# A change to a kernel

A Trainium2 kernel in raw Bass. Each change is traced through the code before it is run; then its result is given, and at the end why.

## The inputs

From the reference program:

~~~python
kernel_name = 'mk_perceiver_d1_seqx_r4_3c84a5'
~~~

The reference program's inputs, by name, type and shape:

~~~text
x: float32 [1, 128, 256]
ctx_1024: float32 [1, 12544, 256]
L0_xattn_Wq: float32 [256, 256]
L0_xattn_bq: float32 [256]
L0_xattn_Wk: float32 [256, 256]
L0_xattn_bk: float32 [256]
L0_xattn_Wv: float32 [256, 256]
L0_xattn_bv: float32 [256]
L0_xattn_Wo: float32 [256, 256]
L0_xattn_bo: float32 [256]
L0_attn_wg_w: float32 [256, 256]
L0_attn_wg_b: float32 [256]
L0_attn_wq_w: float32 [256, 256]
L0_attn_wq_b: float32 [256]
L0_attn_wk_w: float32 [256, 256]
L0_attn_wk_b: float32 [256]
L0_attn_wv_w: float32 [256, 256]
L0_attn_wv_b: float32 [256]
L0_attn_out_w: float32 [256, 256]
L0_attn_out_b: float32 [256]
L0_ffn_attn_norm_w: float32 [256]
L0_ffn_ffn_norm_w: float32 [256]
L0_ffn_wq: float32 [256, 256]
L0_ffn_wk: float32 [256, 256]
L0_ffn_wv: float32 [256, 256]
L0_ffn_wo: float32 [256, 256]
L0_ffn_router_w: float32 [256, 8]
L0_ffn_w1: float32 [8, 256, 512]
L0_ffn_w3: float32 [8, 256, 512]
L0_ffn_w2: float32 [8, 512, 256]
L0_ffn_freqs_cis: float32 [512, 16]
~~~

## The kernel

This version passes the check below. Parts that the changes do not touch are left out, as marked.

~~~python
from contextlib import ExitStack
import concourse.bass as bass
from concourse import mybir
F32 = mybir.dt.float32
F32R = mybir.dt.float32r
I32 = mybir.dt.int32
ALU = mybir.AluOpType
ACT = mybir.ActivationFunctionType
AX_X = mybir.AxisListType.X
P = 128
D = 256
DC = D // P
H = 16
HD = D // H
VW = HD + 1
PAIRS = H // 2
KEYS = 12544
SK = 256
NS = KEYS // SK
BS = 4
NB = (NS + BS - 1) // BS
LAG = BS + 1
LAST = NS - 1 + LAG
RING = 7
VRING = 8
CRING = 4
GROUPS = 4
GH = H // GROUPS
PROBS = 12
EXPERTS = 8
INNER = 512
IC = INNER // P
SCALE = 0.25
MASKED = -4.0e9
EPS_LN, EPS_RMS, EPS_Z = 1e-5, 1e-6, 1e-6
WEIGHTS = ["xq", "xk", "xv", "xo", "aq", "ak", "av", "ag", "ao", "fq", "fk", "fv", "fo"]
BIASES = ["bxq", "bxv", "bxo", "baq", "bak", "bav", "bag", "bao", "anw", "fnw"]
C_ID, C_BM, C_CA, C_HM, C_LT = 0, 128, 256, 384, 392
C_SEL = C_LT + EXPERTS * EXPERTS
C_N = C_SEL + GH * VW
def block_of(n):
    return n // BS
def first_step(b):
    return b * BS
def last_step(b):
    return min(b * BS + BS, NS) - 1
COUNTING = [
    "ch_ready",
    "cl_ready",
    "k_done",
    "kh_ready",
    "kl_ready",
    "kt_load0",
    "kt_load1",
    "v_done",
    "val_ready",
    "mx_done",
    "mx_read",
    "curmax_ready",
    "mparts_ready",
    "bmax_ready",
    "mt_done",
    "mt_read",
    "max_rows",
    "sc_done",
    "exp_ready",
    "pv_done",
    "part_ready",
    "pool_kt",
    "pool_qmat",
]
ONCE = [
    "pool_setup", "dve_ident", "dve_pvzero", "act_wkvh", "dve_wkvl", "dve_vbias",
    "dve_xn", "pe_xnT", "dve_xnT", "pe_q", "dve_qparts", "pe_qT", "dve_q0", "act_q0",
    "dve_dmax", "act_bw", "pe_partT", "dve_partT_read",
    "dve_att", "pe_attT", "dve_attT", "pe_xo",
    "dve_a_xn", "pe_a_xnT", "dve_a_xnT", "pe_a_proj", "dve_a_neg", "dve_a_vg", "act_a_exp", "dve_a_qkv",
    "pe_a_qT", "pe_a_kv", "dve_a_kvr", "pe_a_num", "dve_a_out", "pe_a_outT", "dve_a_outT", "pe_a_o",
    "dve_c_xn", "pe_c_xnT", "dve_c_xnT", "pe_c_proj", "dve_c_qk", "pe_c_qkT", "dve_c_kbd",
    "pe_c_scores", "dve_c_masked", "dve_c_max", "dve_c_sub", "act_c_qT", "act_c_exp", "pe_c_pT", "dve_c_pT", "act_c_pT", "pe_c_pv",
    "dve_c_oT", "pe_c_o", "dve_c_att", "pe_c_attT", "dve_c_attT", "pe_c_proj_o",
    "dve_m_t", "dve_m_root", "pe_m_tT", "dve_m_tT", "dve_m_tparts", "act_m_high", "pool_m_low", "dve_m_low", "pe_m_logits", "dve_m_sub", "act_m_exp", "dve_m_w",
    "pe_m_h1", "pe_m_h3", "act_m_sig", "dve_m_g", "pe_m_gT", "act_m_gT", "pe_m_down", "pe_m_all",
    "dve_fin",
]
LOADS = ["ld_x", "ld_const", "ld_q", "ld_k", "ld_v", "ld_ctx0", "ld_ctx1", "ld_ctx2", "ld_ctx3", "ld_small", "ld_tail",
         "ld_experts0", "ld_experts1", "ld_experts2", "ld_experts3", "experts_loaded", "stored"]
def perceiver_layer(nc, dr, out):
    ctx = ExitStack()
    with ctx:
        def sb(name, shape, dt=F32):
            return ctx.enter_context(nc.sbuf_tensor(name, shape, dt))
        S = {n: ctx.enter_context(nc.semaphore(n)) for n in COUNTING + ONCE + LOADS + ["dve_chain"]}
        x = sb("x_in", [P, D])
        router = sb("router", [P, DC, EXPERTS])
        bias = sb("bias", [P, len(BIASES), D])
        kbias = sb("kbias", [P, 2])
        const = sb("const", [P, C_N])
        freqs = sb("freqs", [P, HD])
        ident_r = sb("ident_r", [P, P], F32R)
        ones = sb("ones", [P, 1])
        bmax = sb("bmax", [P, NB, H])
        small = sb("small", [P, 512])
        merged_t = sb("merged", [P, H * VW])
        m_scale = sb("m_scale", [P, 1])
        xn = sb("xn", [P, D])
        xnT = sb("xnT", [P, DC, P])
        stepmax = sb("stepmax", [P, BS, H])
        curmax = sb("curmax", [P, H])
        maxparts = sb("maxparts", [P, 8, 2, PAIRS], F32R)
        maxT = sb("maxT", [32, P], F32R)
        ARENA = 187 * 1024 - 128
        arena_start = (nc.sbuf_base + 31) // 32 * 32
        arena_end = arena_start + ARENA
        sb("arena", [P, ARENA // 4])
        at = [arena_start]
        def place(name, shape, dt=F32):
            size = 4
            for n in shape[1:]:
                size *= n
            h = nc.alloc_sbuf_tensor_at(name, shape, dt, offset=at[0])
            at[0] += (size + 31) // 32 * 32
            assert at[0] <= arena_end, (name, at[0] - arena_end)
            return h
        kT = place("kT", [P, RING, PAIRS, SK], F32R)
        val = place("val", [P, VRING, 2, H, VW])
        qmat = [place(f"qmat{i}", [P, PAIRS, 2, P], F32R) for i in range(2)]
        qM = place("qM", [P, PAIRS, 2, P], F32R)
        probs_start = at[0]
        probs = [place(f"probs{i}", [P, GH, P]) for i in range(PROBS)]
        tail_start = at[0]
        ctxT = [place(f"ctxT{i}", [P, DC, SK]) for i in range(CRING)]
        cparts = [place(f"cparts{i}", [P, 2, DC, SK], F32R) for i in range(2)]
        wk = place("wk", [P, 2, DC, D], F32R)
        wv = place("wv", [P, 2, DC, D], F32R)
        temps_start = at[0]
        vbias = place("vbias", [P, 2, D])
        kst = [place(f"kst{i}", [P, 2, 2 * SK], F32R) for i in range(2)]
        parts = place("parts", [P, NB, GROUPS * P])
        parts_start = temps_start + 8 * D + 2 * 4096
        at[0] = parts_start
        w = {n: place("w_" + n, [P, DC, D]) for n in ("xk", "xv", "xq")}
        qparts = place("qparts", [P, PAIRS, 2, 4, HD], F32R)
        qnat = place("qnat", [P, D])
        at[0] = tail_start
        for n in WEIGHTS[3:]:
            w[n] = place("w_" + n, [P, DC, D])
        assert at[0] <= temps_start
        at[0] = arena_start
        weights_start = at[0]
        w13 = [place(n, [P, EXPERTS, DC, INNER]) for n in ("w1", "w3")]
# ... lines 152 to 164 left out
        kbd = place("kbd", [P, DC, H // DC, P])
        oT = place("oT", [P, GROUPS, P])
        vaug = place("vaug", [P, H, VW])
        kvr = place("kvr", [P, DC, P + H // DC])
        x1, x2, xl, hres = (place(n, [P, D]) for n in ("x1", "x2", "xl", "hres"))
# ... lines 170 to 172 left out
        B = [ctx.enter_context(nc.psum_tensor(f"bank{i}", [P, 512], F32)) for i in range(8)]
        k_bank, v_bank, mx_bank, sc_bank, pv_bank = B[0], B[1], B[2:4], B[4:7], B[7]
        ident = const[:, C_ID:C_ID + P]
        def bv(first, n=1):
            i = BIASES.index(first)
            return bias[:, i:i + n, :]
        def per_head(v, n):
            return v.unsqueeze(2).broadcast_to([v.shape[0], v.shape[1], n])
        def over_heads(v, n):
            return v.unsqueeze(1).broadcast_to([v.shape[0], n, v.shape[1]])
        block = ctx.enter_context(nc.Block())
        @block.sync
        def _(sp):
            def weight(name):
                return w[name][:, :, :], dr["w_" + name].rearrange("(c p) n -> p c n", p=P)
            def ctx_load(n):
                if n >= CRING:
                    sp.wait_ge(S["cl_ready"], n - CRING + 1)
                sp.dma_start(ctxT[n % CRING][:, :, :], dr["ctxT"][n]).then_inc(S[f"ld_ctx{n % CRING}"], 16)
            def keys_place(n):
                sp.wait_ge(S["kl_ready"], n + 1)
                sp.wait_ge(S["pool_kt"], min(n + 1, RING))
                if n >= RING:
                    sp.wait_ge(S["sc_done"], 8 * (n - RING) + 8)
                for a in range(2):
                    for seg, part in enumerate((0, 1, 0)):
                        row = 64 * a + HD * seg
                        sp.dma_start(kT[row:row + HD, n % RING, :, :].bitcast(F32).rearrange("d (i t) k -> d i (t k)", t=2),
                                     kst[n % 2][64 * a:64 * a + 64, part, :].bitcast(F32)
                                     ).then_inc(S[f"kt_load{n % 2}"], 16)
            def max_rows(b):
                sp.wait_ge(S["mt_read"], b + 1)
                sp.wait_ge(S["pool_qmat"], min(b, 1) + 1)
                if b >= 2:
                    sp.wait_ge(S["sc_done"], 8 * last_step(b - 2) + 8)
                for a in range(2):
                    row = 64 * a + 3 * HD
                    sp.dma_start(qmat[b % 2][row:row + 2, :, a, :].bitcast(F32),
                                 maxT[2 * PAIRS * a:2 * PAIRS * (a + 1), :].bitcast(F32)
                                 ).then_inc(S["max_rows"], 16)
# ... lines 213 to 224 left out
            for t in range(-2, NS + 1):
# ... lines 226 to 236 left out
                if t == NS - 2:
                    sp.wait_ge(S["v_done"], 2 * NS)
                    for name in WEIGHTS[3:]:
                        sp.dma_start(*weight(name)).then_inc(S["ld_tail"], 16)
            sp.wait_ge(S["pv_done"], 2 * NS)
            for e in range(0, EXPERTS, 2):
                for big, name in zip(w13, ("w1", "w3")):
# ... lines 244 to 257 left out
        def _(pool):
            def context_low(n):
                pool.wait_ge(S["ch_ready"], n + 1)
                pool.tensor_tensor(cparts[n % 2][:, 1, :, :], ctxT[n % CRING][:, :, :],
                                   cparts[n % 2][:, 0, :, :].bitcast(F32), ALU.subtract
                                   ).then_inc(S["cl_ready"], 1)
            def key_ones(r):
                pool.memset(kT[:, r, :, :].bitcast(F32), 1.0).then_inc(S["pool_kt"], 1)
            def queries(b):
                if b == 0:
                    pool.wait_ge(S["dve_q0"], 1)
                    pool.wait_ge(S["act_q0"], 1)
                pool.tensor_copy(qmat[b][:, :, :, :], qM[:, :, :, :]).then_inc(S["pool_qmat"], 1)
# ... lines 271 to 273 left out
            pool.memset(qM[:, :, :, :].bitcast(F32), 0.0)
            pool.memset(val[:, :, :, :, HD:VW], 1.0).then_inc(S["pool_setup"], 1)
            key_ones(0)
            context_low(0)
            key_ones(1)
            for t in range(-2, NS):
                if t + 3 < NS:
                    context_low(t + 3)
                if 2 <= t + 4 < RING:
# ... lines 283 to 285 left out
            for e in range(2):
                for which in range(2):
                    pool.wait_ge(S["act_m_high"], 2 * e + which + 1)
                    for c in range(DC):
                        last = pool.tensor_tensor(low13[which][:, e, c, :], w13[which][:, e, c, :],
                                                  high13[:, e, which, c, :].bitcast(F32), ALU.subtract)
                    last.then_inc(S["pool_m_low"], 1)
        @block.scalar
        def _(act):
            def context_high(n):
                act.wait_ge(S[f"ld_ctx{n % CRING}"], 16 * (n // CRING) + 16)
                if n >= 2:
                    act.wait_ge(S["v_done"], 2 * (n - 2) + 2)
                act.activation(cparts[n % 2][:, 0, :, :], ctxT[n % CRING][:, :, :], ACT.Copy
                               ).then_inc(S["ch_ready"], 1)
            def keys_high(n):
                act.wait_ge(S["k_done"], n + 1)
                if n >= 2:
                    act.wait_ge(S[f"kt_load{n % 2}"], 96 * (n // 2))
                for t in range(2):
                    last = act.activation(kst[n % 2][:, 0, t * SK:(t + 1) * SK], k_bank[:, t * SK:(t + 1) * SK],
                                          ACT.Identity, bias=kbias[:, t:t + 1])
                last.then_inc(S["kh_ready"], 1)
            def exponential(n, q):
                k = 8 * n + q
                act.wait_ge(S["sc_done"], k + 1)
                if k >= PROBS:
                    act.wait_ge(S["pv_done"], (k - PROBS) // GROUPS + 1)
                act.activation(probs[k % PROBS][:, :, :], sc_bank[k % 3][:, :].rearrange("p (h q) -> p h q", q=P),
                               ACT.Exp).then_inc(S["exp_ready"], 1)
            def part_out(b):
                act.wait_ge(S["pv_done"], 2 * last_step(b) + 2)
                act.activation(parts[:, b, :], pv_bank[:, :], ACT.Copy).then_inc(S["part_ready"], 1)
            act.wait_ge(S["ld_k"], 32)
            act.activation(wk[:, 0, :, :], w["xk"][:, :, :], ACT.Copy).then_inc(S["act_wkvh"], 1)
            context_high(0)
            act.wait_ge(S["ld_v"], 16)
            act.activation(wv[:, 0, :, :], w["xv"][:, :, :], ACT.Copy).then_inc(S["act_wkvh"], 1)
            for t in range(-2, LAST + 2):
                for q in range(8):
                    n = t - LAG
                    if 0 <= n < NS:
                        exponential(n, q)
                    if q == 1 and t + 3 < NS:
                        context_high(t + 3)
                    if q == 2:
                        for b in range(NB):
                            if n - 1 == last_step(b):
                                part_out(b)
                    if q == 4 and t + 2 < NS:
                        keys_high(t + 2)
                    if t == -2 and q == 5:
                        act.wait_ge(S["pool_setup"], 1)
                        act.wait_ge(S["pe_qT"], 2)
                        for a in range(2):
                            rows = slice(64 * a, 64 * a + 64)
                            last = act.activation(qM[rows, PAIRS // 2:PAIRS, a, :],
                                                  mx_bank[1][rows, :].rearrange("p (h q) -> p h q", q=P), ACT.Copy)
                        last.then_inc(S["act_q0"], 1)
                    if t == NS + 1 and q == 2:
                        act.wait_ge(S["dve_dmax"], 1)
                        act.activation(bmax[:, :, :], bmax[:, :, :], ACT.Exp).then_inc(S["act_bw"], 1)
            act.wait_ge(S["dve_a_neg"], 1)
            act.activation(tc[:, :], tc[:, :], ACT.Exp).then_inc(S["act_a_exp"], 1)
            act.wait_ge(S["dve_a_vg"], 1)
            act.activation(tb[:, D:2 * D], tb[:, D:2 * D], ACT.Exp, scale=-1.0).then_inc(S["act_a_exp"], 1)
            act.wait_ge(S["pe_c_qkT"], 2)
            act.activation(xnT[:, :, :], B[5][:, 0:D].rearrange("p (c n) -> p c n", n=P), ACT.Copy
                           ).then_inc(S["act_c_qT"], 1)
            for g in range(GROUPS):
                act.wait_ge(S["dve_c_sub"], g + 1)
                for h in range(GH * g, GH * (g + 1)):
                    last = act.activation(sm[:, h, :], sm[:, h, :], ACT.Exp, scale=SCALE,
                                          bias=small[:, 48 + h:49 + h])
                last.then_inc(S["act_c_exp"], 1)
            for g in (1, 3):
                act.wait_ge(S["pe_c_pT"], g + 1)
                act.activation(pT[:, GH * g:GH * (g + 1), :],
                               B[g][:, :].rearrange("p (h q) -> p h q", q=P), ACT.Copy).then_inc(S["act_c_pT"], 1)
            def highs(e, i):
                for which in range(2):
                    for c in range(DC):
                        last = act.activation(high13[:, i, which, c, :], w13[which][:, e, c, :], ACT.Copy)
                    last.then_inc(S["act_m_high"], 1)
            act.wait_ge(S["experts_loaded"], 1)
            highs(0, 0)
            highs(1, 1)
            act.wait_ge(S["dve_m_sub"], 1)
            act.activation(small[:, 8:16], small[:, 8:16], ACT.Exp).then_inc(S["act_m_exp"], 1)
            act.wait_ge(S["dve_m_root"], 1)
            def sigmoid(e, i):
                act.wait_ge(S["pe_m_h1"], e + 1)
                if not isinstance(e, int) or e >= 2:
                    act.wait_ge(S["dve_m_g"], e - 1)
                act.activation(sig[i], B[i][:, :], ACT.Sigmoid, scale=m_scale[:, :]).then_inc(S["act_m_sig"], 1)
            def gated_out(e, i, loaded=None):
                if loaded is not None:
                    act.wait_ge(S["experts_loaded"], loaded)
                act.wait_ge(S["pe_m_gT"], e + 1)
                if not isinstance(e, int) or e >= 2:
                    act.wait_ge(S["pe_m_down"], e - 1)
                act.activation(gT[i], B[4 + i][:, :], ACT.Copy).then_inc(S["act_m_gT"], 1)
            sig = [sm[:, 4 * i:4 * i + 4, :].rearrange("p a b -> p (a b)") for i in range(2)]
            gT = [pT[:, 4 * i:4 * i + 4, :].rearrange("p a b -> p (a b)") for i in range(2)]
# ... lines 390 to 405 left out
        def _(pe):
            def transpose_d(src, bank, done):
                for c in range(DC):
                    last = pe.transpose(bank[:, c * P:(c + 1) * P], src[:, c * P:(c + 1) * P], ident)
                last.then_inc(S[done], 1)
            def project(srcT, names, bank):
                for i, name in enumerate(names):
                    for c in range(DC):
                        last = pe.matmul(bank[:, i * D:(i + 1) * D], srcT[:, c, :], w[name][:, c, :],
                                         start=(c == 0), stop=(c == DC - 1))
                return last
            products = [(pw, pc, c) for pw, pc in ((0, 0), (1, 0), (0, 1)) for c in range(DC)]
            def keys(n, t, half):
                if (t, half) == (0, 0):
                    pe.wait_ge(S["cl_ready"], n + 1)
                    if n == 1:
                        pe.wait_ge(S["kl_ready"], 1)
                for i in range(3 * half, 3 * half + 3):
                    pw, pc, c = products[i]
                    last = pe.matmul(k_bank[:, t * SK:(t + 1) * SK], wk[:, pw, c, t * P:(t + 1) * P], cparts[n % 2][:, pc, c, :],
                                     start=(i == 0), stop=(i == 5))
                if (t, half) == (1, 1):
                    last.then_inc(S["k_done"], 1)
            def values(n, j, half):
                if (j, half) == (0, 0) and n >= 1:
                    turned = [b for b in range(NB) if last_step(b) == n - 3]
                    if turned:
                        pe.wait_ge(S["mt_read"], turned[0] + 1)
                    else:
                        pe.wait_ge(S["val_ready"], n)
# ... lines 436 to 441 left out
            def keys_placed(n):
                pe.wait_ge(S[f"kt_load{n % 2}"], 96 * (n // 2) + 96)
            def max_scores(n, p):
                m = 8 * n + p
                if m >= 2:
                    pe.wait_ge(S["mx_read"], m - 1)
                for a in range(2):
                    if p == 0 and a == 1 and 0 < n + 2 < NS:
                        pe.wait_ge(S["kl_ready"], n + 2)
                    last = pe.matmul(mx_bank[p % 2][:, a * SK:(a + 1) * SK], qM[:, p, a, :], kT[:, n % RING, p, :],
                                     start=True, stop=True)
                last.then_inc(S["mx_done"], 1)
            def turn_max(b):
                pe.wait_ge(S["mparts_ready"], 2 * b + 2)
                pe.wait_ge(S["val_ready"], min(last_step(b) + 3, NS))
                pe.transpose(v_bank[:, 0:P].bitcast(F32R), maxparts[:, :, :, :].rearrange("q a s p -> q (a s p)"),
                             ident_r[:, :]).then_inc(S["mt_done"], 1)
            def scores(n, q):
                k, b, j, g = 8 * n + q, block_of(n), q // GROUPS, q % GROUPS
                if n == first_step(b) and q == 0:
                    pe.wait_ge(S["max_rows"], 32 * (b + 1))
                if k >= 3:
                    pe.wait_ge(S["exp_ready"], k - 2)
                for i in range(2):
                    p = 2 * g + i
                    if q == 0 and i == 1 and n + LAG < NS:
                        keys_placed(n + LAG)
                    last = pe.matmul(sc_bank[k % 3][:, i * 2 * P:(i + 1) * 2 * P], kT[:, n % RING, p, j * P:(j + 1) * P],
                                     qmat[b % 2][:, p, :, :], start=True, stop=True)
                last.then_inc(S["sc_done"], 1)
            def weighted_values(n, j):
                b, ch = block_of(n), 2 * n + j
                first, last_chunk = ch == 2 * first_step(b), ch == 2 * last_step(b) + 1
                if first and b > 0:
                    pe.wait_ge(S["part_ready"], b)
                if ch == 0:
                    pe.wait_ge(S["dve_pvzero"], 1)
                for g in range(GROUPS):
                    pe.wait_ge(S["exp_ready"], GROUPS * ch + g + 1)
                    for r in range(GH):
                        last = pe.matmul(pv_bank[32 * r:32 * r + VW, g * P:(g + 1) * P], val[:, n % VRING, j, GH * g + r, :],
                                         probs[(GROUPS * ch + g) % PROBS][:, r, :], start=(first and g == 0), stop=last_chunk,
                                         skip_group_check=True)
                last.then_inc(S["pv_done"], 1)
            def keep_busy(n):
                for _ in range(n):
                    pe.matmul(B[6][:, 0:P], ident, ident, start=True, stop=True)
            def turn_part(b):
                pe.wait_ge(S["part_ready"], b + 1)
                if b == 0:
                    pe.wait_ge(S["kl_ready"], NS)
                if b == 1:
                    pe.wait_ge(S["mt_read"], NB)
                if b >= 2:
                    pe.wait_ge(S["dve_partT_read"], b - 1)
                for g in range(GROUPS):
                    last = pe.matmul(B[b % 2][:, g * GH * VW:(g + 1) * GH * VW], parts[:, b, g * P:(g + 1) * P],
                                     const[:, C_SEL:C_SEL + GH * VW], start=True, stop=True)
                last.then_inc(S["pe_partT"], 1)
            pe.wait_ge(S["ld_const"], 16)
            pe.wait_ge(S["dve_xn"], 1)
            transpose_d(xn, B[4], "pe_xnT")
            pe.wait_ge(S["dve_wkvl"], 1)
            for t in range(2):
                for half in range(2):
                    keys(0, t, half)
            pe.wait_ge(S["dve_xnT"], 1)
            pe.wait_ge(S["ld_q"], 32)
            project(xnT, ["xq"], B[5]).then_inc(S["pe_q"], 1)
# ... lines 511 to 530 left out
            for t in range(LAST + 2):
                n = t - LAG
                for q in range(8):
                    if q == 0 and n < 0:
                        keys_placed(t)
                    if 0 <= n < NS:
                        scores(n, q)
                    if t < NS:
                        max_scores(t, q)
                    if q == 2:
                        for b in range(NB):
                            if t == last_step(b) + 1:
                                turn_max(b)
                    if t + 2 < NS:
                        if q < 4:
                            keys(t + 2, q // 2, q % 2)
                        else:
                            values(t + 2, (q - 4) // 2, q % 2)
                    if q == 1 and 0 <= n - 1:
                        weighted_values(n - 1, 0)
                        weighted_values(n - 1, 1)
                    if t > NS and q % 4 == 3 and 2 * (t - NS - 1) + q // 4 < NB - 3:
                        turn_part(2 * (t - NS - 1) + q // 4)
            for b in range(NB - 3, NB):
                turn_part(b)
            keep_busy(8)
            pe.wait_ge(S["dve_att"], 1)
            transpose_d(xn, B[0], "pe_attT")
            keep_busy(3)
            pe.wait_ge(S["dve_attT"], 1)
            pe.wait_ge(S["ld_tail"], 16 * (len(WEIGHTS) - 3))
            pe.wait_ge(S["ld_small"], 48)
            project(xnT, ["xo"], B[1]).then_inc(S["pe_xo"], 1)
            keep_busy(6)
            pe.wait_ge(S["dve_a_xn"], 1)
            transpose_d(xn, B[0], "pe_a_xnT")
            keep_busy(3)
# ... lines 568 to 661 left out
            def turn(e, i):
                pe.wait_ge(S["dve_m_g"], e + 1)
                if not isinstance(e, int) or e >= 2:
                    pe.wait_ge(S["act_m_gT"], e - 1)
                for k in range(IC):
                    last = pe.transpose(B[4 + i][:, k * P:(k + 1) * P], sm[:, 8 + 4 * i + k, :], ident)
                last.then_inc(S["pe_m_gT"], 1)
            def down(e, i, first, final):
                pe.wait_ge(S["act_m_gT"], e + 1)
                for k in range(IC):
                    last = pe.matmul(B[6][:, 0:D], pT[:, 4 * i + k, :], w2[:, e, k, :],
                                     start=(first and k == 0), stop=(final and k == IC - 1))
                last.then_inc(S["pe_m_down"], 1)
                if final:
                    return last
# ... lines 677 to 693 left out
        def _(dve):
            links = [0]
            def link(ins):
                links[0] += 1
                ins.then_inc(S["dve_chain"], 1)
                dve.wait_ge(S["dve_chain"], links[0])
            def root_guess(v, y):
                link(dve.tensor_scalar(y.bitcast(I32), v.bitcast(I32), -0.5, float(0x5F3759DF), ALU.mult, ALU.add))
            def root_steps(minus_half_v, y, tmp):
                for _ in range(3):
                    link(dve.tensor_scalar(tmp, y, y, minus_half_v, ALU.mult, ALU.mult))
                    link(dve.tensor_scalar(y, tmp, 1.5, y, ALU.add, ALU.mult))
            def moments(src):
                link(dve.bn_stats(small[:, 0:6], src))
                link(dve.bn_aggr(small[:, 6:8], small[:, 0:6]))
# ... lines 709 to 712 left out
            def variance():
                dve.tensor_scalar(ln_half, var, EPS_LN, -0.5, ALU.add, ALU.mult)
                link(dve.tensor_scalar(ln_var, var, EPS_LN, None, ALU.add))
            def layernorm(dst, src):
                moments(src)
                variance()
                root_guess(ln_var, ln_root)
                root_steps(ln_half, ln_root, ln_tmp)
                return dve.tensor_scalar(dst, src, mean, ln_root, ALU.subtract, ALU.mult)
            def turned(dst, bank, pe_signal, signal):
                dve.wait_ge(S[pe_signal], 1)
                dve.tensor_copy(dst[:, :, :], bank[:, 0:D].rearrange("p (c n) -> p c n", n=P)).then_inc(S[signal], 1)
            def keys_low(n):
                dve.wait_ge(S["kh_ready"], n + 1)
                for t in range(2):
                    cols = slice(t * SK, (t + 1) * SK)
                    last = dve.scalar_tensor_tensor(kst[n % 2][:, 1, cols], k_bank[:, cols], kbias[:, t:t + 1],
                                                    kst[n % 2][:, 0, cols].bitcast(F32), ALU.add, ALU.subtract)
                last.then_inc(S["kl_ready"], 1)
            def values_out(n):
                dve.wait_ge(S["v_done"], 2 * n + 2)
                if n >= VRING:
                    dve.wait_ge(S["pv_done"], 2 * (n - VRING) + 2)
                dve.tensor_tensor(val[:, n % VRING, :, :, 0:HD].rearrange("p j h d -> p (j h) d"),
                                  v_bank[:, :].rearrange("p (g d) -> p g d", d=HD),
                                  vbias[:, :, :].rearrange("p j (h d) -> p (j h) d", d=HD), ALU.add
                                  ).then_inc(S["val_ready"], 1)
            def step_max(n, p):
                dve.wait_ge(S["mx_done"], 8 * n + p + 1)
                dve.tensor_reduce(stepmax[:, n % BS, 2 * p:2 * p + 2],
                                  mx_bank[p % 2][:, :].rearrange("p (a k) -> p a k", a=2), AX_X, ALU.max
                                  ).then_inc(S["mx_read"], 1)
            def block_max(b):
                dve.wait_ge(S["mx_read"], 8 * last_step(b) + 8)
                count = last_step(b) + 1 - first_step(b)
                dve.tensor_reduce(curmax[:, :], stepmax[:, 0:count, :].rearrange("p s h -> p h s"), AX_X, ALU.max
                                  ).then_inc(S["curmax_ready"], 1)
                dve.wait_ge(S["curmax_ready"], b + 1)
                if b >= 1:
                    dve.wait_ge(S["mt_done"], b)
                heads = curmax[:, :].rearrange("q (p a) -> q a p", a=2)
                dve.tensor_scalar(maxparts[:, 0:2, 0, :], heads, -1.0, None, ALU.mult).then_inc(S["mparts_ready"], 1)
                dve.wait_ge(S["mparts_ready"], 2 * b + 1)
                dve.scalar_tensor_tensor(maxparts[:, 0:2, 1, :], heads, -1.0, maxparts[:, 0:2, 0, :].bitcast(F32),
                                         ALU.mult, ALU.subtract).then_inc(S["mparts_ready"], 1)
                dve.tensor_scalar(bmax[:, b, :], curmax[:, :], 1.0, None, ALU.mult).then_inc(S["bmax_ready"], 1)
            def max_turned(b):
                dve.wait_ge(S["mt_done"], b + 1)
                if b >= 1:
                    dve.wait_ge(S["max_rows"], 32 * b)
                dve.tensor_copy(maxT[:, :], v_bank[0:32, 0:P]).then_inc(S["mt_read"], 1)
            dve.memset(pv_bank[:, :], 0.0).then_inc(S["dve_pvzero"], 1)
            dve.wait_ge(S["ld_x"], 16)
            layernorm(xn[:, :], x[:, :]).then_inc(S["dve_xn"], 1)
            dve.wait_ge(S["act_wkvh"], 1)
            dve.tensor_tensor(wk[:, 1, :, :], w["xk"][:, :, :], wk[:, 0, :, :].bitcast(F32), ALU.subtract
                              ).then_inc(S["dve_wkvl"], 1)
            turned(xnT, B[4], "pe_xnT", "dve_xnT")
            dve.wait_ge(S["act_wkvh"], 2)
            dve.tensor_tensor(wv[:, 1, :, :], w["xv"][:, :, :], wv[:, 0, :, :].bitcast(F32), ALU.subtract
                              ).then_inc(S["dve_wkvl"], 1)
            dve.wait_ge(S["ld_const"], 16)
            dve.tensor_copy(ident_r[:, :], ident).then_inc(S["dve_ident"], 1)
            keys_low(0)
            dve.wait_ge(S["ld_q"], 32)
            dve.tensor_copy(vbias[:, :, :], over_heads(bv("bxv")[:, 0, :], 2)).then_inc(S["dve_vbias"], 1)
            dve.wait_ge(S["pe_q"], 1)
            link(dve.tensor_tensor(qnat[:, :], B[5][:, 0:D], bv("bxq")[:, 0, :], ALU.add))
            dve.wait_ge(S["pool_setup"], 1)
            q4 = qnat[:, :].rearrange("q (p a d) -> q p a d", a=2, d=HD)
            for seg in (0, 1):
                last = dve.tensor_scalar(qparts[:, :, :, seg, :], q4, SCALE, None, ALU.mult)
            link(last)
            dve.scalar_tensor_tensor(qparts[:, :, :, 2, :], q4, SCALE, qparts[:, :, :, 0, :].bitcast(F32),
                                     ALU.mult, ALU.subtract).then_inc(S["dve_qparts"], 1)
            dve.wait_ge(S["dve_vbias"], 1)
            values_out(0)
# ... lines 790 to 792 left out
                last = dve.tensor_copy(qM[rows, 0:PAIRS // 2, a, :], mx_bank[0][rows, :].rearrange("p (h q) -> p h q", q=P))
            last.then_inc(S["dve_q0"], 1)
            keys_low(1)
            for t in range(LAST + 2):
                for b in range(NB):
                    if t == last_step(b) + 1:
                        block_max(b)
                for q in range(8):
                    if t < NS:
                        step_max(t, q)
                    if q == 1 and t + 1 < NS:
                        values_out(t + 1)
                    if q == 3:
                        for b in range(NB):
                            if t == last_step(b) + 1:
                                max_turned(b)
                    if q == 5 and t + 2 < NS:
                        keys_low(t + 2)
            dve.wait_ge(S["ld_small"], 48)
            dve.wait_ge(S["bmax_ready"], NB)
            link(dve.tensor_reduce(small[:, 16:32], bmax[:, :, :].rearrange("p b h -> p h b"), AX_X, ALU.max))
            dve.tensor_tensor(bmax[:, :, :], bmax[:, :, :], over_heads(small[:, 16:32], NB), ALU.subtract
                              ).then_inc(S["dve_dmax"], 1)
            dve.wait_ge(S["act_bw"], 1)
            merged = merged_t[:, :].rearrange("p (h v) -> p h v", v=VW)
            piece = small[:, 224:224 + H * VW].rearrange("p (h v) -> p h v", v=VW)
            for b in range(NB):
                dve.wait_ge(S["pe_partT"], b + 1)
                bank = B[b % 2][:, 0:H * VW].rearrange("p (h v) -> p h v", v=VW)
                ins = dve.tensor_tensor(merged if b == 0 else piece, bank, per_head(bmax[:, b, :], VW), ALU.mult)
                ins.then_inc(S["dve_partT_read"], 1)
                dve.wait_ge(S["dve_partT_read"], b + 1)
                if b:
                    link(dve.tensor_tensor(merged, merged, piece, ALU.add))
            link(dve.reciprocal(small[:, 32:48], merged[:, :, HD]))
            dve.tensor_tensor(xn[:, :].rearrange("p (h d) -> p h d", d=HD), merged[:, :, 0:HD],
                              per_head(small[:, 32:48], HD), ALU.mult).then_inc(S["dve_att"], 1)
            turned(xnT, B[0], "pe_attT", "dve_attT")
            link(dve.tensor_tensor(x1[:, :], x[:, :], bv("bxo")[:, 0, :], ALU.add))
            dve.wait_ge(S["pe_xo"], 1)
            link(dve.tensor_tensor(x1[:, :], B[1][:, 0:D], x1[:, :], ALU.add))
            moments(x1[:, :])
            dve.tensor_scalar(xn[:, :], x1[:, :], mean, None, ALU.subtract).then_inc(S["dve_a_xn"], 1)
            variance()
            root_guess(ln_var, ln_root)
            turned(xnT, B[0], "pe_a_xnT", "dve_a_xnT")
            root_steps(ln_half, ln_root, ln_tmp)
            dve.wait_ge(S["pe_a_proj"], 1)
            link(dve.scalar_tensor_tensor(ta[:, :], B[1][:, :], ln_root,
                                          bv("baq", 2).rearrange("p s n -> p (s n)"), ALU.mult, ALU.add))
            dve.tensor_scalar(tc[:, :], ta[:, :], 0.0, None, ALU.min).then_inc(S["dve_a_neg"], 1)
            dve.wait_ge(S["act_a_exp"], 1)
            dve.scalar_tensor_tensor(ta[:, :], ta[:, :], 0.0, tc[:, :], ALU.max, ALU.add).then_inc(S["dve_a_qkv"], 1)
            dve.wait_ge(S["pe_a_proj"], 2)
            dve.scalar_tensor_tensor(tb[:, :], B[2][:, :], ln_root,
# ... lines 848 to 851 left out
            dve.wait_ge(S["act_a_exp"], 2)
            link(dve.tensor_scalar(tb[:, D:2 * D], tb[:, D:2 * D], 1.0, None, ALU.add))
            dve.reciprocal(tc[:, 0:P], tb[:, D:D + P])
            dve.wait_ge(S["pe_a_kv"], 1)
            for c in range(DC):
                dve.tensor_tensor(kvr[:, c, 0:P], B[4][:, c * D:c * D + P], const[:, C_BM:C_BM + P], ALU.mult)
                last = dve.tensor_scalar(kvr[:, c, P:P + H // DC], const[:, C_HM:C_HM + H // DC],
                                         B[4][:, c * D + P:c * D + P + 1], None, ALU.mult)
            last.then_inc(S["dve_a_kvr"], 1)
            dve.reciprocal(tc[:, P:D], tb[:, D + P:2 * D])
# ... lines 862 to 912 left out
            def masked(g):
                dve.wait_ge(S["pe_c_scores"], g + 1)
                dve.tensor_tensor(sm[:, GH * g:GH * (g + 1), :], B[4 + g][:, :].rearrange("p (h k) -> p h k", k=P),
                                  over_heads(const[:, C_CA:C_CA + P], GH), ALU.add).then_inc(S["dve_c_masked"], 1)
            def row_max(g):
                dve.wait_ge(S["dve_c_masked"], g + 1)
                dve.tensor_reduce(small[:, 16 + GH * g:16 + GH * (g + 1)], sm[:, GH * g:GH * (g + 1), :], AX_X, ALU.max
                                  ).then_inc(S["dve_c_max"], 1)
            def minus_max(g):
                dve.wait_ge(S["dve_c_max"], g + 1)
                dve.tensor_scalar(small[:, 48 + GH * g:48 + GH * (g + 1)], small[:, 16 + GH * g:16 + GH * (g + 1)],
                                  -SCALE, None, ALU.mult).then_inc(S["dve_c_sub"], 1)
            masked(0)
            for g in range(GROUPS):
# ... lines 927 to 939 left out
            dve.tensor_tensor(xn[:, :].rearrange("p (h d) -> p h d", d=HD), o[:, :, 0:HD],
                              per_head(small[:, 32:48], HD), ALU.mult).then_inc(S["dve_c_att"], 1)
            turned(xnT, B[0], "pe_c_attT", "dve_c_attT")
            dve.wait_ge(S["pe_c_proj_o"], 1)
# ... lines 944 to 948 left out
            dve.tensor_tensor(tparts[:, 1, :, :], B[0][:, 0:D].rearrange("p (c n) -> p c n", n=P),
                              tparts[:, 0, :, :].bitcast(F32), ALU.subtract).then_inc(S["dve_m_tparts"], 1)
            link(dve.bn_aggr(small[:, 6:8], small[:, 0:6]))
            link(dve.tensor_scalar(square, mean, mean, var, ALU.mult, ALU.add))
# ... lines 953 to 960 left out
            E = EXPERTS
# ... lines 962 to 981 left out
            def low(e, i, which):
                dve.wait_ge(S["act_m_high"], 2 * e + (which + 1))
                dve.tensor_tensor(low13[which][:, e, :, :], w13[which][:, e, :, :],
                                  high13[:, i, which, :, :].bitcast(F32), ALU.subtract
                                  ).then_inc(S["dve_m_low"], 1)
# ... lines 987 to 1010 left out
MATRICES = {"w_xq": ("L0_xattn_Wq", True), "w_xk": ("L0_xattn_Wk", True), "w_xv": ("L0_xattn_Wv", True),
# ... lines 1012 to 1016 left out
VECTORS = {"bxq": "L0_xattn_bq", "bxv": "L0_xattn_bv", "bxo": "L0_xattn_bo",
           "baq": "L0_attn_wq_b", "bak": "L0_attn_wk_b", "bav": "L0_attn_wv_b", "bag": "L0_attn_wg_b",
           "bao": "L0_attn_out_b", "anw": "L0_ffn_attn_norm_w", "fnw": "L0_ffn_ffn_norm_w"}
def constants(np):
    c = np.zeros((P, C_N), np.float32)
    i = np.arange(P)
    c[:, C_ID:C_ID + P] = np.eye(P)
    c[:, C_BM:C_BM + P] = i[:, None] // HD == i[None, :] // HD
    c[:, C_CA:C_CA + P] = np.where(i[:, None] >= i[None, :], 0.0, MASKED)
    c[:, C_HM:C_HM + P // HD] = i[:, None] // HD == np.arange(P // HD)[None, :]
    e = np.arange(EXPERTS)
    c[:, C_LT:C_LT + EXPERTS * EXPERTS] = (e[None, :] < e[:, None]).reshape(1, -1)
    v = np.arange(GH * VW)
    c[:, C_SEL:C_SEL + GH * VW] = i[:, None] == (v // VW * 32 + v % VW)[None, :]
    return c
def key_columns(a):
    n = a.ndim - 1
    parted = a.reshape(a.shape[:-1] + (PAIRS // 2, 2, 2, HD))
    return parted.transpose(tuple(range(n)) + (n + 1, n + 2, n + 3, n)).reshape(a.shape)
def kernel(**inputs):
# ... lines 1037 to 1050 left out
    dr = {n: nc.dram_tensor(f"in_{n}", a.shape, mybir.dt.from_np(a.dtype), kind="ExternalInput").ap()
          for n, a in arrays.items()}
    out = nc.dram_tensor("out", (P, D), F32, kind="ExternalOutput").ap()
# ... lines 1054 to 1057 left out
~~~

## The check

Each version is built for the chip and then run in the instruction-level simulator with its race detector on. The run must end, and the outputs must be finite and agree with the reference within bounds. A version can fail by a data race, a semaphore race, a deadlock, NaN or inf, wrong values, a read of memory that it has not written, or a refusal by the build. The simulator fills memory that was never written with NaN and refuses most reads of bytes that still belong to an earlier tile.

## Change 1, to the kernel above

~~~diff
--- before.py
+++ after.py
@@ -58,7 +58,11 @@
     "mx_read",
     "curmax_ready",
     "mparts_ready",
-    "bmax_ready",
+    "fade_diff",
+    "run_kept",
+    "fade_ready",
+    "faded",
+    "joined",
     "mt_done",
     "mt_read",
     "max_rows",
@@ -72,7 +76,7 @@
 ONCE = [
     "pool_setup", "dve_ident", "dve_pvzero", "act_wkvh", "dve_wkvl", "dve_vbias",
     "dve_xn", "pe_xnT", "dve_xnT", "pe_q", "dve_qparts", "pe_qT", "dve_q0", "act_q0",
-    "dve_dmax", "act_bw", "pe_partT", "dve_partT_read",
+    "pe_partT", "dve_partT_read",
     "dve_att", "pe_attT", "dve_attT", "pe_xo",
     "dve_a_xn", "pe_a_xnT", "dve_a_xnT", "pe_a_proj", "dve_a_neg", "dve_a_vg", "act_a_exp", "dve_a_qkv",
     "pe_a_qT", "pe_a_kv", "dve_a_kvr", "pe_a_num", "dve_a_out", "pe_a_outT", "dve_a_outT", "pe_a_o",
@@ -99,13 +103,13 @@
         freqs = sb("freqs", [P, HD])
         ident_r = sb("ident_r", [P, P], F32R)
         ones = sb("ones", [P, 1])
-        bmax = sb("bmax", [P, NB, H])
+        fade = sb("fade", [P, 2, H])
         small = sb("small", [P, 512])
         merged_t = sb("merged", [P, H * VW])
         m_scale = sb("m_scale", [P, 1])
         xn = sb("xn", [P, D])
         xnT = sb("xnT", [P, DC, P])
-        stepmax = sb("stepmax", [P, BS, H])
+        stepmax = sb("stepmax", [P, BS + 1, H])
         curmax = sb("curmax", [P, H])
         maxparts = sb("maxparts", [P, 8, 2, PAIRS], F32R)
         maxT = sb("maxT", [32, P], F32R)
@@ -136,7 +140,7 @@
         temps_start = at[0]
         vbias = place("vbias", [P, 2, D])
         kst = [place(f"kst{i}", [P, 2, 2 * SK], F32R) for i in range(2)]
-        parts = place("parts", [P, NB, GROUPS * P])
+        part = place("part", [P, GROUPS * P])
         parts_start = temps_start + 8 * D + 2 * 4096
         at[0] = parts_start
         w = {n: place("w_" + n, [P, DC, D]) for n in ("xk", "xv", "xq")}
@@ -315,7 +319,14 @@
                                ACT.Exp).then_inc(S["exp_ready"], 1)
             def part_out(b):
                 act.wait_ge(S["pv_done"], 2 * last_step(b) + 2)
-                act.activation(parts[:, b, :], pv_bank[:, :], ACT.Copy).then_inc(S["part_ready"], 1)
+                if b >= 1:
+                    act.wait_ge(S["pe_partT"], b)
+                act.activation(part[:, :], pv_bank[:, :], ACT.Copy).then_inc(S["part_ready"], 1)
+            def fade_out(b):
+                act.wait_ge(S["fade_diff"], b)
+                if b >= 3:
+                    act.wait_ge(S["faded"], b - 2)
+                act.activation(fade[:, b % 2, :], fade[:, b % 2, :], ACT.Exp).then_inc(S["fade_ready"], 1)
             act.wait_ge(S["ld_k"], 32)
             act.activation(wk[:, 0, :, :], w["xk"][:, :, :], ACT.Copy).then_inc(S["act_wkvh"], 1)
             context_high(0)
@@ -342,9 +353,10 @@
                             last = act.activation(qM[rows, PAIRS // 2:PAIRS, a, :],
                                                   mx_bank[1][rows, :].rearrange("p (h q) -> p h q", q=P), ACT.Copy)
                         last.then_inc(S["act_q0"], 1)
-                    if t == NS + 1 and q == 2:
-                        act.wait_ge(S["dve_dmax"], 1)
-                        act.activation(bmax[:, :, :], bmax[:, :, :], ACT.Exp).then_inc(S["act_bw"], 1)
+                    if q == 5:
+                        for b in range(1, NB):
+                            if t == last_step(b) + 1:
+                                fade_out(b)
             act.wait_ge(S["dve_a_neg"], 1)
             act.activation(tc[:, :], tc[:, :], ACT.Exp).then_inc(S["act_a_exp"], 1)
             act.wait_ge(S["dve_a_vg"], 1)
@@ -473,7 +485,7 @@
                 b, ch = block_of(n), 2 * n + j
                 first, last_chunk = ch == 2 * first_step(b), ch == 2 * last_step(b) + 1
                 if first and b > 0:
-                    pe.wait_ge(S["part_ready"], b)
+                    pe.wait_ge(S["joined"], b)
                 if ch == 0:
                     pe.wait_ge(S["dve_pvzero"], 1)
                 for g in range(GROUPS):
@@ -488,14 +500,8 @@
                     pe.matmul(B[6][:, 0:P], ident, ident, start=True, stop=True)
             def turn_part(b):
                 pe.wait_ge(S["part_ready"], b + 1)
-                if b == 0:
-                    pe.wait_ge(S["kl_ready"], NS)
-                if b == 1:
-                    pe.wait_ge(S["mt_read"], NB)
-                if b >= 2:
-                    pe.wait_ge(S["dve_partT_read"], b - 1)
                 for g in range(GROUPS):
-                    last = pe.matmul(B[b % 2][:, g * GH * VW:(g + 1) * GH * VW], parts[:, b, g * P:(g + 1) * P],
+                    last = pe.matmul(pv_bank[:, g * GH * VW:(g + 1) * GH * VW], part[:, g * P:(g + 1) * P],
                                      const[:, C_SEL:C_SEL + GH * VW], start=True, stop=True)
                 last.then_inc(S["pe_partT"], 1)
             pe.wait_ge(S["ld_const"], 16)
@@ -549,10 +555,10 @@
                     if q == 1 and 0 <= n - 1:
                         weighted_values(n - 1, 0)
                         weighted_values(n - 1, 1)
-                    if t > NS and q % 4 == 3 and 2 * (t - NS - 1) + q // 4 < NB - 3:
-                        turn_part(2 * (t - NS - 1) + q // 4)
-            for b in range(NB - 3, NB):
-                turn_part(b)
+                    if q == 3:
+                        for b in range(NB):
+                            if n - 1 == last_step(b):
+                                turn_part(b)
             keep_busy(8)
             pe.wait_ge(S["dve_att"], 1)
             transpose_d(xn, B[0], "pe_attT")
@@ -739,14 +745,16 @@
                                   ).then_inc(S["val_ready"], 1)
             def step_max(n, p):
                 dve.wait_ge(S["mx_done"], 8 * n + p + 1)
-                dve.tensor_reduce(stepmax[:, n % BS, 2 * p:2 * p + 2],
+                dve.tensor_reduce(stepmax[:, 1 + n % BS, 2 * p:2 * p + 2],
                                   mx_bank[p % 2][:, :].rearrange("p (a k) -> p a k", a=2), AX_X, ALU.max
                                   ).then_inc(S["mx_read"], 1)
             def block_max(b):
                 dve.wait_ge(S["mx_read"], 8 * last_step(b) + 8)
                 count = last_step(b) + 1 - first_step(b)
-                dve.tensor_reduce(curmax[:, :], stepmax[:, 0:count, :].rearrange("p s h -> p h s"), AX_X, ALU.max
-                                  ).then_inc(S["curmax_ready"], 1)
+                if b >= 1:
+                    dve.wait_ge(S["run_kept"], b)
+                dve.tensor_reduce(curmax[:, :], stepmax[:, (0 if b else 1):1 + count, :].rearrange("p s h -> p h s"),
+                                  AX_X, ALU.max).then_inc(S["curmax_ready"], 1)
                 dve.wait_ge(S["curmax_ready"], b + 1)
                 if b >= 1:
                     dve.wait_ge(S["mt_done"], b)
@@ -755,12 +763,33 @@
                 dve.wait_ge(S["mparts_ready"], 2 * b + 1)
                 dve.scalar_tensor_tensor(maxparts[:, 0:2, 1, :], heads, -1.0, maxparts[:, 0:2, 0, :].bitcast(F32),
                                          ALU.mult, ALU.subtract).then_inc(S["mparts_ready"], 1)
-                dve.tensor_scalar(bmax[:, b, :], curmax[:, :], 1.0, None, ALU.mult).then_inc(S["bmax_ready"], 1)
+            def fade_diff(b):
+                if b >= 3:
+                    dve.wait_ge(S["faded"], b - 2)
+                dve.tensor_tensor(fade[:, b % 2, :], stepmax[:, 0, :], curmax[:, :], ALU.subtract
+                                  ).then_inc(S["fade_diff"], 1)
+            def keep_running(b):
+                if b >= 1:
+                    dve.wait_ge(S["fade_diff"], b)
+                dve.tensor_scalar(stepmax[:, 0, :], curmax[:, :], 1.0, None, ALU.mult).then_inc(S["run_kept"], 1)
+            def fade_joined(b):
+                dve.wait_ge(S["fade_ready"], b)
+                dve.wait_ge(S["joined"], b)
+                dve.tensor_tensor(merged, merged, per_head(fade[:, b % 2, :], VW), ALU.mult).then_inc(S["faded"], 1)
+            def join(b):
+                dve.wait_ge(S["pe_partT"], b + 1)
+                turned_part = pv_bank[:, 0:H * VW].rearrange("p (h v) -> p h v", v=VW)
+                if b == 0:
+                    dve.tensor_copy(merged, turned_part).then_inc(S["joined"], 1)
+                else:
+                    dve.wait_ge(S["faded"], b)
+                    dve.tensor_tensor(merged, merged, turned_part, ALU.add).then_inc(S["joined"], 1)
             def max_turned(b):
                 dve.wait_ge(S["mt_done"], b + 1)
                 if b >= 1:
                     dve.wait_ge(S["max_rows"], 32 * b)
                 dve.tensor_copy(maxT[:, :], v_bank[0:32, 0:P]).then_inc(S["mt_read"], 1)
+            merged = merged_t[:, :].rearrange("p (h v) -> p h v", v=VW)
             dve.memset(pv_bank[:, :], 0.0).then_inc(S["dve_pvzero"], 1)
             dve.wait_ge(S["ld_x"], 16)
             layernorm(xn[:, :], x[:, :]).then_inc(S["dve_xn"], 1)
@@ -802,28 +831,30 @@
                         step_max(t, q)
                     if q == 1 and t + 1 < NS:
                         values_out(t + 1)
-                    if q == 3:
+                    if q == 2:
                         for b in range(NB):
                             if t == last_step(b) + 1:
                                 max_turned(b)
+                    if q == 3:
+                        for b in range(NB - 1):
+                            if t == last_step(b) + 1:
+                                if b >= 1:
+                                    fade_diff(b)
+                                keep_running(b)
                     if q == 5 and t + 2 < NS:
                         keys_low(t + 2)
+                    if q == 4:
+                        for b in range(1, NB):
+                            if t - LAG == last_step(b):
+                                fade_joined(b)
+                            if t == NS and b == NB - 1:
+                                fade_diff(b)
+                    if q == 5:
+                        for b in range(NB):
+                            if t - LAG - 1 == last_step(b):
+                                join(b)
             dve.wait_ge(S["ld_small"], 48)
-            dve.wait_ge(S["bmax_ready"], NB)
-            link(dve.tensor_reduce(small[:, 16:32], bmax[:, :, :].rearrange("p b h -> p h b"), AX_X, ALU.max))
-            dve.tensor_tensor(bmax[:, :, :], bmax[:, :, :], over_heads(small[:, 16:32], NB), ALU.subtract
-                              ).then_inc(S["dve_dmax"], 1)
-            dve.wait_ge(S["act_bw"], 1)
-            merged = merged_t[:, :].rearrange("p (h v) -> p h v", v=VW)
-            piece = small[:, 224:224 + H * VW].rearrange("p (h v) -> p h v", v=VW)
-            for b in range(NB):
-                dve.wait_ge(S["pe_partT"], b + 1)
-                bank = B[b % 2][:, 0:H * VW].rearrange("p (h v) -> p h v", v=VW)
-                ins = dve.tensor_tensor(merged if b == 0 else piece, bank, per_head(bmax[:, b, :], VW), ALU.mult)
-                ins.then_inc(S["dve_partT_read"], 1)
-                dve.wait_ge(S["dve_partT_read"], b + 1)
-                if b:
-                    link(dve.tensor_tensor(merged, merged, piece, ALU.add))
+            dve.wait_ge(S["joined"], NB)
             link(dve.reciprocal(small[:, 32:48], merged[:, :, HD]))
             dve.tensor_tensor(xn[:, :].rearrange("p (h d) -> p h d", d=HD), merged[:, :, 0:HD],
                               per_head(small[:, 32:48], HD), ALU.mult).then_inc(S["dve_att"], 1)
~~~

### Trace

Step 1. Hunks in order.
- Semaphores: `bmax_ready`, `dve_dmax` and `act_bw` go; `fade_diff`, `run_kept`, `fade_ready`, `faded` and `joined` come.
- SBUF: `bmax` becomes `fade` [P, 2, H]; `stepmax` gets a fifth row; `parts` [P, NB, 512] becomes a single `part` [P, 512].
- ACT: `part_out` waits `pe_partT` and writes `part`; `fade_out` is new, at q 5; the final exponential over `bmax` goes.
- PE: `weighted_values` waits `joined` instead of `part_ready`; `turn_part` writes `pv_bank` and loses three waits; it is called inside the loop at q 3.
- DVE: `step_max` uses rows 1..4; `block_max` includes row 0; `fade_diff`, `keep_running`, `fade_joined` and `join` are new; `max_turned` moves from q 3 to q 2; the tail merge becomes one wait on `joined`.

Step 2. Constants. NS = 12544/256 = 49, BS = 4, NB = 13, LAG = 5, LAST = 53. `last_step(0)` = 3, `last_step(10)` = 43, `last_step(11)` = 47, `last_step(12)` = min(52, 49) - 1 = 48. The last block has one step. PE and DVE loops run t = 0..54.

Step 3. Space and aliasing. `fade` takes 128 bytes where `bmax` took 832; `stepmax` grows by 64. `part` is 2048 bytes starting at temps_start + 2048 + 8192, which is `parts_start`, so it lies over `w_xk`. The first write, `part_out(0)`, is behind `pv_done` 8, a chain that runs through `keys`, which follow `dve_wkvl`, the last printed read of `w_xk`. That closes.

Step 4. Is `stepmax[:, 0]` read unwritten? Block 0 reduces rows 1:5, written by steps 0..3. `keep_running(0)` at t = 4, q 3 fills row 0 and raises `run_kept` to 1. `block_max(1)` at t = 8 waits `run_kept` 1 and reduces rows 0:5. Block 12: count = 1, rows 0:2; step 48 wrote row 1 + 0. The rows are right, and `run_kept` 12 comes from `keep_running(11)` at t = 48, since `range(NB - 1)` includes 11.

Step 5. Hazards on `curmax` and row 0. `fade_diff(b)` reads both after `curmax_ready`; `keep_running(b)` waits `fade_diff` b before it overwrites row 0; `block_max(b+1)` waits `run_kept` b+1 before it overwrites `curmax`. The `maxparts` reads of `curmax` are finished because `max_turned(b)` waited `mt_done`, itself behind `mparts_ready` 2b+2. No unordered access is left there.

Step 6. The moved `max_turned`. At t = 4, q 2 DVE waits `mt_done` 1. PE issues `turn_max(0)` at t = 4, q 2, after `max_scores(4, 2)`. It needs `mparts_ready` 2 and `val_ready` 6; `values_out(5)` is the sixth increment, issued at DVE q 1. Both precede the DVE wait, so this one cannot stall. At the end `val_ready` is capped at 49, met at t = 47.

Step 7. `fade` slots. `fade_diff(3)` at t = 16 reuses slot 1 and waits `faded` 1; `fade_joined(1)` is at t = 7 + 5 = 12. `fade_diff(12)` runs at t = 49, q 4, and needs `faded` 10; `fade_joined(10)` is at t = 48. `fade_out(12)` at ACT t = 49, q 5 waits `fade_diff` 12: reachable. The in-place exponential is followed by `fade_ready`, which `fade_joined` waits. Operands are SBUF fp32, legal for both engines.

Step 8. `turn_part` into `pv_bank`. Can it hit ACT's read of the bank? `pe.wait_ge(S["part_ready"], b + 1)` holds it until the copy completes. It writes 4 × 68 = 272 columns on all 128 partitions, inside one bank. DVE `join` waits `pe_partT` b+1, and the next block's first matmul waits `joined`. That bank chain is closed.

Step 9. Do the turned values disturb the next block? Its first matmul in each quadrant (g = 0, r = 0..3) has start set; the Trainium skill's PSUM page says such a matmul clears the bits of the whole bank in its quadrants, so later groups overwrite first and then accumulate. Rows 17..31 of each quadrant now hold finite old turned values, which `C_SEL` multiplies by zero. No NaN comes from there, since `dve_pvzero` covered the bank at the start.

Step 10. Ordinary block boundary, b = 1. `part_out(0)` at ACT t = 9, q 2; `turn_part(0)` at PE t = 9, q 3; `join(0)` at DVE t = 3 + 6 = 9, q 5, raising `joined` to 1. `weighted_values(4, 0)` at PE t = 10, q 1 waits `joined` 1. `fade_joined(1)` at DVE t = 12, q 4 waits `joined` 1, already issued for. `join(1)` at t = 13 waits `faded` 1. The order works.

Step 11. Middle block, b = 6. `join(5)` at t = 23 + 6 = 29; `fade_joined(6)` at t = 27 + 5 = 32; `join(6)` at t = 33. For every full block the fade comes three steps after the previous join. Block 11: `join(10)` at t = 49, `fade_joined(11)` at t = 52. Good.

Step 12. Does the one-step last block keep that distance? `if t - LAG == last_step(b): fade_joined(b)` with b = 12 gives t = 48 + 5 = 53, at q 4. `if t - LAG - 1 == last_step(b): join(b)` with b = 11 gives t = 47 + 6 = 53, at q 5. So in DVE program order the fade of block 12 stands before the join of block 11.

Step 13. Values needed. `fade_joined(12)` has `dve.wait_ge(S["joined"], b)`, so `joined` >= 12. The increments are one per `join`: `join(0)`..`join(10)` give 11. The twelfth is `join(11)`, on the same DVE queue behind this very wait. No other engine increments `joined`. The wait is never met.

Step 14. Could anything skip it? `range(1, NB)` includes 12, and the wait is unconditional. Its first wait, `fade_ready` 12, is met by `fade_out(12)` at t = 49. At t = 53 PE completes `weighted_values(47)` and `turn_part(11)`, then at t = 54 stops on `joined` 12 before `weighted_values(48, 0)`. ACT stops at `part_out(12)`, wanting `pv_done` 98. All follow DVE.

Step 15. Remaining places. `part` reuse: `part_out(b)` waits `pe_partT` b, so the previous transposed read is over. Dropping the B[0]/B[1] waits is harmless, as `turn_part` no longer writes those banks. The tail waits `joined` 13, then reads `merged`; it is never reached. `dve_partT_read` is simply unused.

Step 16. Weighing. The running maximum, the fade slots and the PSUM reuse are ordered by printed waits, and nothing suspicious precedes t = 53. The self-wait on DVE at t = 53 is certain on every schedule, since it depends only on the queue order and 49 = 12·4 + 1. The forecast is a hang there.

Verdict before the run: it deadlocks (chance of passing: 2 in 100).

### Result

The version deadlocked.

~~~text
DeadlockException: Deadlock detected!
simulate(): machine quiescent with 14 timeline(s) still parked — deadlock:
  Core 0: DVE waits for an instruction of its own.
  The program has branches, so an instruction said to be still to come may never run.
  Core 0: DVE is stuck at I-10235 (TensorTensor, kernel.py:778): joined (Sem117) is 11 and must be >= 12. DVE I-10238 (TensorTensor, kernel.py:786) would add 1, but comes 2 instructions after this wait, on the same engine; 1 more instruction would add to it.
  Core 0: ACT is stuck at I-2477 (EventSemaphore, just before kernel.py:32
~~~

## Trying a fix

Steps 12 and 13 found it: `joined` 11 against 12 at kernel.py:778 is `fade_joined(12)`, and I-10238 at line 786 is `join(11)`. The fade must stand between `join(b - 1)` and `join(b)`; one step later does that for every block, the one-step last block included.

~~~diff
--- before.py
+++ after.py
@@ -846,5 +846,5 @@
                     if q == 4:
                         for b in range(1, NB):
-                            if t - LAG == last_step(b):
+                            if t - LAG - 1 == last_step(b):
                                 fade_joined(b)
                             if t == NS and b == NB - 1:
~~~

`join(11)` stands at t = 53, `fade_joined(12)` now at t = 54, q 4, and `join(12)` at q 5. The new risk is slot reuse: `fade_diff(12)` at t = 49, q 4 needs `faded` 10, now raised at that same t and q. The loop over b issues `fade_joined(10)` first, so it holds, and `fade_out(12)` follows. A fault in the tail that the deadlock hid remains possible. Chance of passing: 88 in 100.

The patched version passed the check.

The run confirms that the moved call ends the deadlock and that no second fault shows in the check; the patched version was not run on a chip. The patch cures the fault. It gives up one step of lead between the fade and `join(b)` for blocks 1 to 11, which had no fault. - Another place to mend is the same step, with `fade_joined` called after the `join` loop.

## Why change 1 failed

The deciding rule comes from the code and the message: a wait cannot be met by an increment queued behind it on its own engine. The Trainium skill's "Debugging Trainium Hangs" page lists unsatisfiable semaphore waits as a cause of hangs, so a chip would hang too (not run). Before the change the merge ran after the loop, in block order, so a short last block could not turn the order round.

The trace in hindsight. The forecast was right, and steps 12 and 13 decided it. The pass of the patched version also supports the running maximum, the fade slots and the reuse of `pv_bank` in steps 4 to 11, for the simulator only. Step 14 has ACT held at `part_out(12)`; the message shows ACT parked but is cut off before it names the wait, so that place rests on the code alone.

To carry over. When per-block work with different lags is placed in one in-order loop, compute the issue slots for the short last block as well as a full one, and check that each wait on the same engine's own increment comes after that increment.
